# A change to a kernel

A Trainium2 kernel in raw Bass. Each change is traced through the code before it is run; then its result is given, and at the end why.

## The inputs

The reference program's inputs, by name, type and shape:

~~~text
x: float32 [4, 1024, 1024]
fside_BxSx1_0: float32 [4, 1024, 1]
cond_2048: float32 [4, 1024]
L0_ffn_G: float32 [1024, 8]
L0_ffn_gate_w: float32 [8, 128, 1024]
L0_ffn_up_w: float32 [8, 128, 1024]
L0_ffn_down_w: float32 [8, 1024, 128]
L0_ffn_lora_A: float32 [8, 16, 1024]
L0_ffn_lora_B: float32 [8, 1024, 16]
~~~

## The kernel

This version passes the check below. Parts that the changes do not touch are left out, as marked.

~~~python
from contextlib import ExitStack
import concourse.bass as bass
from concourse import mybir
ALU = mybir.AluOpType
ACT = mybir.ActivationFunctionType
AX = mybir.AxisListType
F32 = mybir.dt.float32
F16 = mybir.dt.float16
BF16 = mybir.dt.bfloat16
I32 = mybir.dt.int32
U32 = mybir.dt.uint32
P = 128
CREDIT = 1
# ... lines 14 to 22 left out
LOW_LIFT = 2.0 ** 11
RANGE = 2.0 ** 14
ROUTE_LIFT = 2.0 ** 12
def build(nc, x, side, cond, G, gate_w, up_w, down_w, lora_A, lora_B, out):
    B, S, H = x.shape
    E, F, _ = gate_w.shape
    R = lora_A.shape[1]
    C = S // P
    HT = H // P
    NJ = 2 * E + 1
    LORA = 2 * E
    NK = E + 1
    HALVES = 2
    TOK = S // HALVES
    CH = C // HALVES
    SLOTS = HALVES * NK
    N2 = H // TOK
    OUTS = C * N2
    PARTS = 3
# ... lines 42 to 54 stand in the diff
        def ps(name, shape, dt=F32):
            return ctx.enter_context(nc.psum_tensor(name, shape, dt))
        def sem(name):
            return ctx.enter_context(nc.semaphore(name))
# ... lines 59 to 61 left out
        wd_parts = sb("wd_parts", [P, NK, 2, H], F16)
        maskT = sb("maskT", [P, HT, S], F16)
        mask = sb("mask", [P, NV], F16)
        v = sb("v", [P, C, S], F32)
        gated = sb("gated", [P, 2, NK, TOK], F16)
        t_row = sb("t_row", [P, S], F32)
        stage = sb("stage", [P, 2, H], F32)
        act_out = sb("act_out", [P, 2, TOK], F32)
        ones = sb("ones", [P, P], F32)
        neg_half = sb("neg_half", [P, P], F32)
        ident = sb("ident", [P, P], F16)
# ... lines 73 to 93 stand in the diff
        top_at = rt_part(2, U32)
# ... lines 95 to 116 stand in the diff
        po = ps("po", [P, N2, TOK])
        pwb = ps("pwb", [P, TOK])
        pm = ps("pm", [P, TOK])
        scores = pm[:, 0:C * PARTS * E].rearrange("p (c k e) -> p c e k", c=C, k=PARTS)
        total = pm[:, 200:201]
        wT_ps = pm[0:PARTS * E, TOK // 2:TOK].bitcast(F16)
        turn_ps = [b[:, :].bitcast(F16).rearrange("p (t k) -> p t k", t=HT) for b in (pm, pwb)]
        w_banks = [b.bitcast(F16).rearrange("p (t k) -> p t k", t=HT)
# ... lines 125 to 139 stand in the diff
            sem(n) for n in ("threshold_ready", "dve_counted", "act_counted", "summed"))
        mask_ready, v_free, v_whole, mask_turned, maskT_ready = (
            sem(n) for n in ("mask_ready", "v_free", "v_whole", "mask_turned", "maskT_ready"))
        scores_ready, logits_ready, probs_ready, route_ready, route_turned, route_stored = (
            sem(n) for n in ("scores_ready", "logits_ready", "probs_ready", "route_ready",
                             "route_turned", "route_stored"))
        gate_up_done, act_done, route_spread, routed, high_ready, gated_ready = (
            sem(n) for n in ("gate_up_done", "act_done", "route_spread", "routed", "high_ready",
                             "gated_ready"))
        down_done, out_added = sem("down_done"), sem("out_added")
        residual_landed = [sem(f"residual_landed{i}") for i in range(2)]
        batch_written = sem("batch_written")
        out_stored = [sem(f"out_stored{i}") for i in range(2)]
        x_rows = x.rearrange("b (p c) h -> b p c h", c=C)
        out_rows = out.rearrange("b (p c) h -> b p c h", c=C)
        side_rows = side.rearrange("b (p c) o -> b p (c o)", c=C)
# ... lines 156 to 196 stand in the diff
            def body(b):
                def load_residual(i):
                    sp.dma_start(stage[:, i % 2, :], x_rows[b][:, i, :]).then_inc(
# ... lines 200 to 202 left out
                for i in range(C):
                    sp.wait_ge(out_added, CREDIT + OUTS * b + N2 * (i + 1))
                    sp.dma_start(out_rows[b][:, i, :], stage[:, i % 2, :]).then_inc(
                        out_stored[i % 2], 16)
                    if i + 2 < C:
                        sp.wait_ge(out_stored[i % 2], 64 * b + 16 * (i // 2 + 1))
                        load_residual(i + 2)
                for i in range(2):
                    sp.wait_ge(out_stored[i], 64 * b + 64)
                sp.sem_inc(batch_written, 1)
            with sp.Fori(0, B) as b:
# ... lines 214 to 221 stand in the diff
            nc.gpsimd.memset(neg_ones, -1.0)
            nc.gpsimd.memset(tiny, FLT_TINY)
            nc.gpsimd.memset(ident32, 0.0)
# ... lines 225 to 256 left out
            def diagonal(n):
                pool.wait_ge(v_scaled, C * (n + 1))
                pool.sem_inc(v_whole, 1)
# ... lines 260 to 264 left out
            def one_bit(a, c_, d_):
                nc.gpsimd.tensor_scalar(c_, a, TO_POWER, 1.0, ALU.mult, ALU.mult)
                pool.drain()
                nc.gpsimd.tensor_tensor(d_, c_, a, ALU.subtract)
# ... lines 269 to 317 stand in the diff
            pe.sem_inc(w_turned, CREDIT)
            pe.sem_inc(down_turned, CREDIT)
            pe.wait_ge(consts_ready, 1)
            def sum_partitions(n, k, shared):
                pe.wait_ge(dve_counted, SUMS * n + k + 1)
                if shared:
                    pe.wait_ge(act_counted, act_counts(n, k))
                last = pe.matmul(total, ones[:, :], dve_cnt, start=True, stop=not shared)
# ... lines 326 to 331 stand in the diff
                    pe.wait_ge(hi_cut, 2 * e + i + 1)
                    for t in range(HT):
# ... lines 334 to 348 stand in the diff
                if c >= 2:
                    pe.wait_ge(maskT_ready, C * n + c - 1)
                for t in range(HT):
# ... lines 352 to 378 stand in the diff
                                         maskT[:, t, c * P:(c + 1) * P],
                                         g_parts[:, t, :, :].rearrange("p k e -> p (k e)"),
                                         start=(t == 0), stop=(t == HT - 1))
                last.then_inc(scores_ready, 1)
                def first_layer(tile, bank, half):
                    for t in range(HT):
                        for w in (w1_hi, w1_lo):
                            last = pe.matmul(bank, w[:, t, tile, :],
# ... lines 387 to 389 left out
                    return last
                def spread_route(half, k):
                    pe.wait_ge(route_stored, HALVES * b + half + 1)
# ... lines 393 to 398 stand in the diff
                        pe.wait_ge(routed, CREDIT + SLOTS * b + max(slot - 1, 0))
                        last = first_layer(2 * s, pg[:, slot % 2, :], half)
                        if s == E:
# ... lines 402 to 409 stand in the diff
                            first_layer(2 * s + 1, pu[:, slot % 2, :], half).then_inc(gate_up_done, 1)
# ... lines 411 to 427 stand in the diff
                                if c == 0 and n == 0 and k in (0, NK - 2, NK - 1):
                                    pe.wait_ge(gated_ready, CREDIT + SLOTS * b + NK * half
                                               + max(k + 1, NK - 2))
                                if k == 0 and half == 0 and bank == 0:
                                    pe.wait_ge(wd_cut, NK)
                                tok, col = slice(c * P, (c + 1) * P), slice(n * TOK, (n + 1) * TOK)
                                ends = dict(start=(k == 0), stop=(k == NK - 1))
                                pe.matmul(high, gated[:, 0, k, tok], wd_parts[:, k, 1, col], **ends)
                                pe.matmul(cross, gated[:, 0, k, tok], wd_parts[:, k, 0, col],
                                          start=(k == 0), stop=False)
# ... lines 438 to 464 stand in the diff
                act.wait_ge(diag_done, n + 1)
                act.wait_ge(threshold_ready, act_threshold(n, k))
                nc.scalar.activation(mask[:, DVE_COLS:NV], v_flat[:, DVE_COLS:NV], ACT.Sign,
# ... lines 468 to 523 stand in the diff
                    for s in range(NK):
                        slot = NK * half + s
# ... lines 526 to 530 left out
                        act.wait_ge(gated_ready, CREDIT + SLOTS * b + max(slot - 1, 0))
                        nc.scalar.activation(act_out[:, slot % 2, :], pg[:, slot % 2, :],
                                             ACT.Silu if s < E else ACT.Copy,
                                             scale=descale[:, 2 * s:2 * s + 1]).then_inc(act_done, 1)
# ... lines 535 to 549 stand in the diff
        @block.vector
        def _(dve):
            V = nc.vector
# ... lines 553 to 568 stand in the diff
            def coefficients(n):
                dve.wait_ge(exp_done, C * (n + 1))
                V.reciprocal(coef, row_sum)
                dve.drain()
                V.scalar_tensor_tensor(coef, coef, 1.0 / float(S) ** 0.5, side_t, ALU.mult, ALU.mult)
                dve.drain()
            def scale(n, c):
                V.scalar_tensor_tensor(v[:, c, :], v[:, c, :], coef[:, c:c + 1], t_row[:, :],
                                       ALU.mult, ALU.mult).then_inc(v_scaled, 1)
            def first_threshold(n):
                dve.wait_ge(summed, SUMS * n + 1)
# ... lines 580 to 587 left out
            def next_threshold(n, k, shared):
                dve.wait_ge(summed, SUMS * n + k + 1)
                now, miss = now_pair[:, 0:1], now_pair[:, 1:2]
                V.tensor_scalar(miss, total, (P * ACT_COLS / 2 if shared else 0) - float(K_TOP), None,
                                ALU.add)
                dve.drain()
                for flag, op in ((miss_pos, ALU.is_ge), (miss_neg, ALU.is_lt)):
                    V.tensor_scalar(flag.bitcast(I32), miss.to_broadcast([P, 2]), 0.0, None, op)
                dve.drain()
                V.copy_predicated(lo_pair, miss_pos.bitcast(I32), now_pair)
                V.copy_predicated(hi_pair, miss_neg.bitcast(I32), now_pair)
                dve.drain()
                if k == 1:
                    V.tensor_scalar(gap, miss, SLOPE / K_TOP, -0.4, ALU.mult, ALU.max)
                    V.tensor_scalar(width, miss_pos[:, 0:1].bitcast(I32), 0.002, -0.001,
                                    ALU.mult, ALU.add)
                    dve.drain()
                    V.scalar_tensor_tensor(gap, gap, 1.0, width, ALU.min, ALU.add)
                    dve.drain()
                    V.scalar_tensor_tensor(now, gap, now, now, ALU.mult, ALU.add)
                else:
                    V.tensor_tensor(gap, lo_pair[:, 1:2], hi_pair[:, 1:2], ALU.subtract)
                    V.tensor_tensor(width, hi_pair[:, 0:1], lo_pair[:, 0:1], ALU.subtract)
                    dve.drain()
                    V.reciprocal(gap, gap)
                    dve.drain()
                    V.tensor_tensor(gap, gap, lo_pair[:, 1:2], ALU.mult)
                    dve.drain()
                    V.scalar_tensor_tensor(now, gap, width, lo_pair[:, 0:1], ALU.mult, ALU.add)
            def step(n, k, shared, before_shared):
                if k == 1:
                    first_threshold(n)
                else:
                    next_threshold(n, k - 1, before_shared)
                dve.drain()
                dve.sem_inc(threshold_ready, 1)
                if k == 1:
                    dve.wait_ge(diag_done, n + 1)
# ... lines 626 to 636 stand in the diff
                                  cnt[32 * q:32 * (q + 1), :].to_broadcast([32, 32]))
# ... lines 638 to 643 left out
            def general_mask(n):
# ... lines 645 to 649 left out
                with dve.Fori(0, 32):
# ... lines 651 to 659 left out
                    V.tensor_scalar(mask[:, :], v_flat, cand, None, ALU.is_ge, ALU.add,
                                    accum_out=part_cnt)
# ... lines 662 to 684 left out
                V.tensor_scalar(mask[:, :], v_flat, cand, None, ALU.is_equal, ALU.add,
                                accum_out=eq_cnt)
# ... lines 687 to 702 left out
                for c in range(C):
# ... lines 704 to 707 left out
                    V.scalar_tensor_tensor(tie, table[:, :], quota, tie, ALU.is_le, ALU.mult)
                    dve.drain()
# ... lines 710 to 716 stand in the diff
                with dve.If(missed != 0):
# ... lines 718 to 729 stand in the diff
            V.scalar_tensor_tensor(pair, sides[:, :, 0], W_LIFT * W_LIFT, sides[:, :, 1],
                                   ALU.mult, ALU.mult)
            dve.drain()
# ... lines 733 to 741 stand in the diff
            V.tensor_scalar(miss_pos, top_bounds, TO_POWER, None, ALU.mult)
            dve.drain()
            V.tensor_tensor(miss_neg, miss_pos, top_bounds, ALU.subtract)
# ... lines 745 to 750 left out
            V.tensor_copy(down_scale, bounds[:, 1:2]).then_inc(scales_ready, 1)
# ... lines 752 to 754 left out
            V.tensor_scalar(sides[:, :, 1], sides[:, :, 1], gate_scale, None, ALU.mult)
# ... lines 756 to 767 stand in the diff
                dve.drain()
# ... lines 769 to 774 left out
                V.tensor_tensor(logits, logits, top8[:, :, 0:1].to_broadcast([P, C, E]),
                                ALU.subtract).then_inc(logits_ready, 1)
# ... lines 777 to 789 left out
                for part in range(PARTS):
                    last = V.tensor_copy(w_parts[:, :, part, :], rest)
# ... lines 792 to 812 left out
            def add_output(b, bank):
                tile, n = bank // N2, bank % N2
                dve.wait_ge(down_done, OUTS * b + bank + 1)
                if n == 0:
                    dve.wait_ge(residual_landed[tile % 2], 64 * b + 16 * (tile // 2 + 1))
                part = stage[:, tile % 2, n * TOK:(n + 1) * TOK]
                half = bank // (CH * N2)
                V.scalar_tensor_tensor(part, pu[:, (n + half) % 2, :], low_scale, part,
                                       ALU.mult, ALU.add)
                dve.drain()
# ... lines 823 to 857 stand in the diff
            body(B - 1, False)
# ... lines 859 to 879 left out
~~~

## The check

Each version is built for the chip and then run in the instruction-level simulator with its race detector on. The run must end, and the outputs must be finite and agree with the reference within bounds. A version can fail by a data race, a semaphore race, a deadlock, NaN or inf, wrong values, a read of memory that it has not written, or a refusal by the build. The simulator fills memory that was never written with NaN and refuses most reads of bytes that still belong to an earlier tile.

## Change 1, to the kernel above

~~~diff
--- before.py
+++ after.py
@@ -42,13 +42,19 @@
     NV = C * S
     ACT_COLS = NV - DVE_COLS
     STEPS = SEARCH_STEPS
-    ALONE = 5
-    SUMS = STEPS + 2
+    ALONE = E
+    AHEAD = 2
+    SMALL = 152
+    SUMS = STEPS + 1
     assert F == P and E * R == P and E == 8 and TOK == 512 and C == 8 and N2 == 2
-    SLOT_SCALE = {1: (0, 1), 2: (2, 3), 3: (4, 5), 4: (6, 7)}
-    SLOT_STEP = {5: 1, 6: 2, 7: 3, 8: 4}
-    BANK_STEP = {0: 5, 1: 6, 2: 7, 3: 8, 4: 9, 5: 10}
-    MASK_BANK, CHECK_BANK = 6, 7
+    PLACES = NK + CH * N2
+    EXPS_AT = {0: (0, 1, 2), 1: (3, 4, 5), 2: (6, 7)}
+    SCALE_AT = {3: (0, 1, 2, 3), 4: (4, 5, 6, 7)}
+    STEP_AT = {5: 1, **{9 + 2 * i: i + 2 for i in range(STEPS - 2)}}
+    MASK_AT = {PLACES + NK + i: i for i in range(2)}
+    CHECK_AT = max(MASK_AT) + 2
+    TURN_AT = {CHECK_AT + 1 + i: (2 * i, 2 * i + 1) for i in range(CH)}
+    assert max(STEP_AT) + 2 <= min(MASK_AT)
     with ExitStack() as ctx:
         def sb(name, shape, dt):
             return ctx.enter_context(nc.sbuf_tensor(name, shape, dt))
@@ -73,21 +79,28 @@
         pick = sb("pick", [PARTS * E, NK, P], F16)
         wT = sb("wT", [PARTS * E, TOK], F16)
         w_parts = sb("w_parts", [P, C, PARTS, E], F16)
-        small = sb("small", [P, 132], F32)
+        small = sb("small", [P, SMALL], F32)
         v_flat = v[:, :, :].rearrange("p c s -> p (c s)")
         w_stage = maskT[:, :, :].rearrange("p a b -> p (a b)").bitcast(F32).rearrange(
             "p (n k) -> p n k", n=4)
         wd_whole = wd_parts[:, :, :, :].rearrange("p k a h -> p (k a h)").bitcast(F32).rearrange(
             "p (k h) -> p k h", k=NK)
         gated_flat = gated[:, :, :, :].rearrange("p a k t -> p (a k t)")
+        upper = gated_flat[:, 4 * H:8 * H].bitcast(F32).rearrange("p (n k) -> p n k", n=2)
+        unused = gated_flat[:, 8 * H:9 * H]
+        raw = [[w_stage[:, 0, :], w_stage[:, 1, :], w_stage[:, 2, :]],
+               [w_stage[:, 3, :], upper[:, 0, :], upper[:, 1, :]]]
         half_hi = [gated_flat[:, i * H:(i + 1) * H] for i in range(2)]
         half_lo = [gated_flat[:, (2 + i) * H:(3 + i) * H] for i in range(2)]
         stage_flat = stage[:, :, :].rearrange("p a b -> p (a b)")
         ident32 = stage_flat[:, 0:P]
         g_raw = stage_flat[:, P:P + HT * E].rearrange("p (a e) -> p a e", a=HT)
         g_rest = stage_flat[:, 2 * P:2 * P + HT * E].rearrange("p (a e) -> p a e", a=HT)
-        wd_high = stage_flat.bitcast(F16).rearrange("p (n h) -> p n h", h=H)
         rt = act_out[:, :, :].rearrange("p a b -> p (a b)")
+        def down_whole(k):
+            if isinstance(k, int) and k >= NK - AHEAD:
+                return (stage_flat[:, H:2 * H], rt)[k - (NK - AHEAD)]
+            return wd_whole[:, bass.ds(k + AHEAD, 1), :].rearrange("p o h -> p (o h)")
         def rt_part(i, dt=F32):
             return rt[:, i * C * E:(i + 1) * C * E].bitcast(dt).rearrange("p (c e) -> p c e", c=C)
         logits, top8, prob, onehot, rest = (rt_part(i) for i in (0, 1, 3, 4, 5))
@@ -95,22 +108,24 @@
         cells = [0]
         def cell(n=1):
             cells[0] += n
-            assert cells[0] <= 132
+            assert cells[0] <= SMALL
             return small[:, cells[0] - n:cells[0]]
         descale = cell(NJ + 1)
         expert_no = cell(E)
         neg_max, row_sum, coef, side_t = cell(C), cell(C), cell(C), cell(C)
         z_route = cell(C)
-        dve_cnt, act_cnt = cell(), cell()
+        dve_cnts, act_cnt = cell(2), cell()
+        dve_cnt = dve_cnts[:, 0:1]
         lo_pair, hi_pair, now_pair = cell(2), cell(2), cell(2)
         miss_pos, miss_neg = cell(2), cell(2)
         gap, width, t_sum, miss_all = cell(), cell(), cell(), cell()
         w_sum, w_c, w_d, w_scale = cell(2), cell(2), cell(2), cell(2)
         bit, code, cand, flip, keep = cell(), cell(), cell(), cell(), cell()
         part_cnt, all_cnt, eq_cnt, quota, carry, gt_all = (cell() for _ in range(6))
-        neg_ones, tiny = cell(), cell()
+        neg_ones, tiny = cell(2), cell(2)
         bounds, top_bounds = cell(2), cell(2)
         pair = cell(E)
+        wd_sums = cell(NK)
         gate_scale, down_scale, out_scale, low_scale = (cell() for _ in range(4))
         pg = ps("pg", [P, 2, TOK])
         pu = ps("pu", [P, 2, TOK])
@@ -125,15 +140,17 @@
                    for b in (pg[:, 0, :], pg[:, 1, :], pu[:, 0, :], pu[:, 1, :])]
         down_bank = po[:, :, :].rearrange("p a b -> p (a b)").rearrange("p (t k) -> p t k", t=HT)
         x_landed = [sem(f"x_landed{c}") for c in range(C)]
+        x0_landed = [sem(f"x0_landed{c}") for c in range(C)]
+        t0_landed, side0_landed = sem("t0_landed"), sem("side0_landed")
         t_landed, side_landed, g_landed = sem("t_landed"), sem("side_landed"), sem("g_landed")
-        w_landed = [sem(f"w_landed{i}") for i in range(3)]
+        w_landed = [[sem(f"w_landed{par}_{i}") for i in range(3)] for par in range(2)]
         consts_ready = sem("consts_ready")
         w_summed, w_scaled, hi_cut, w_cut = (sem(n) for n in ("w_summed", "w_scaled", "hi_cut", "w_cut"))
         w_turned, down_turned, w_stored = sem("w_turned"), sem("down_turned"), sem("w_stored")
         g_cut = sem("g_cut")
-        bounds_ready, bounds_spread, scales_ready, wd_scaled, wd_high_cut, wd_cut, wd_summed = (
+        bounds_ready, bounds_spread, scales_ready, wd_scaled, wd_high_cut, wd_cut = (
             sem(n) for n in ("bounds_ready", "bounds_spread", "scales_ready", "wd_scaled",
-                             "wd_high_cut", "wd_cut", "wd_summed"))
+                             "wd_high_cut", "wd_cut"))
         max_ready, exp_done, v_scaled, diag_done = (
             sem(n) for n in ("max_ready", "exp_done", "v_scaled", "diag_done"))
         threshold_ready, dve_counted, act_counted, summed = (
@@ -156,41 +173,46 @@
         down_rows = down_w.rearrange("e (t p) f -> e p t f", p=P)
         lora_B_rows = lora_B.rearrange("e (t p) r -> p t e r", p=P)
         lora_A_rows = lora_A.rearrange("e r h -> (e r) h")
-        def load_batch(q, n):
-            q.dma_start(side_t, side_rows[n]).then_inc(side_landed, 16)
-            q.dma_start(t_row[:, :], cond_rows(n)).then_inc(t_landed, 16)
+        def load_batch(q, n, side_sem, t_sem, x_sems):
+            q.dma_start(side_t, side_rows[n]).then_inc(side_sem, 16)
+            q.dma_start(t_row[:, :], cond_rows(n)).then_inc(t_sem, 16)
             for c in range(C):
-                q.dma_start(v[:, c, :], x_rows[n][:, c, :]).then_inc(x_landed[c], 16)
+                q.dma_start(v[:, c, :], x_rows[n][:, c, :]).then_inc(x_sems[c], 16)
         def cond_rows(n):
             return cond[n].partition_broadcast(P)
         def act_counts(n, k):
-            first = STEPS - ALONE
             if isinstance(n, int) and n == 0:
                 return k - ALONE
-            return first + STEPS * (n - 1) + k
+            return STEPS - 1 - ALONE + (STEPS - 1) * (n - 1) + k
         block = ctx.enter_context(nc.Block())
         @block.sync
         def _(sp):
+            load_batch(sp, 0, side0_landed, t0_landed, x0_landed)
             sp.dma_start(g_raw, G.rearrange("(t p) e -> p t e", p=P)).then_inc(g_landed, 16)
-            def load_weights(e, lora):
-                sp.wait_ge(w_cut, CREDIT + 2 * e)
+            def load_weights(e, par, lora, first):
+                tiles, landed = raw[par], w_landed[par]
+                if not first:
+                    sp.wait_ge(w_cut, 2 * (e - 1))
                 if lora:
-                    sp.dma_start(w_stage[:, 0, :], lora_A_rows).then_inc(w_landed[0], 16)
+                    sp.dma_start(tiles[0], lora_A_rows).then_inc(landed[0], 16)
                 else:
-                    sp.dma_start(w_stage[:, 0, :], gate_w[e]).then_inc(w_landed[0], 16)
-                    sp.dma_start(w_stage[:, 1, :], up_w[e]).then_inc(w_landed[1], 16)
-                sp.wait_ge(down_turned, CREDIT + e)
-                tile = w_stage[:, 2, :]
+                    sp.dma_start(tiles[0], gate_w[e]).then_inc(landed[0], 16)
+                    sp.dma_start(tiles[1], up_w[e]).then_inc(landed[1], 16)
+                if not first:
+                    sp.wait_ge(down_turned, CREDIT + e - 1)
                 if lora:
                     for t in range(HT):
-                        sp.dma_start(tile[:, t * P:(t + 1) * P].rearrange("p (e r) -> p e r", e=E),
-                                     lora_B_rows[:, t]).then_inc(w_landed[2], 16)
+                        sp.dma_start(tiles[2][:, t * P:(t + 1) * P].rearrange("p (e r) -> p e r", e=E),
+                                     lora_B_rows[:, t]).then_inc(landed[2], 16)
                 else:
-                    sp.dma_start(tile.rearrange("p (t f) -> p t f", t=HT),
-                                 down_rows[e]).then_inc(w_landed[2], 16)
-            with sp.Fori(0, E) as e:
-                load_weights(e, False)
-            load_weights(E, True)
+                    sp.dma_start(tiles[2].rearrange("p (t f) -> p t f", t=HT),
+                                 down_rows[e]).then_inc(landed[2], 16)
+            for e in range(2):
+                load_weights(e, e, False, True)
+            with sp.Fori(1, E // 2) as i:
+                for par in range(2):
+                    load_weights(2 * i + par, par, False, False)
+            load_weights(E, 0, True, False)
             sp.wait_ge(down_turned, CREDIT + NK)
             sp.wait_ge(g_cut, 1)
             sp.wait_ge(wd_cut, NK)
@@ -214,8 +236,6 @@
                 body(b)
         @block.gpsimd
         def _(pool):
-            load_batch(pool, 0)
-            pool.sem_inc(w_cut, CREDIT)
             nc.gpsimd.memset(ones[:, :], 1.0)
             nc.gpsimd.memset(neg_half[:, :], -0.5)
             nc.gpsimd.memset(ident[:, :], 0.0)
@@ -269,49 +289,50 @@
                 pool.drain()
                 nc.gpsimd.tensor_tensor(a, c_, d_, ALU.subtract)
                 pool.drain()
-            def cut(e, i):
-                s, c_, d_, sc = (a[:, i:i + 1] for a in (w_sum, w_c, w_d, w_scale))
-                pool.wait_ge(w_summed, 2 * e + i + 1)
-                nc.gpsimd.tensor_tensor(s, s, tiny, ALU.add)
+            def find_scales(e, par, n_tiles):
+                s, c_, d_, sc, one, low_end = (
+                    a[:, 0:n_tiles] for a in (w_sum, w_c, w_d, w_scale, neg_ones, tiny))
+                pool.wait_ge(w_summed, 2 * e + n_tiles)
+                nc.gpsimd.tensor_tensor(s, s, low_end, ALU.add)
                 pool.drain()
                 nc.gpsimd.tensor_scalar(s, s, 1.0 / W_LIFT, 1.0, ALU.mult, ALU.mult)
                 pool.drain()
                 one_bit(s, c_, d_)
-                nc.gpsimd.tensor_tensor(sc, s, neg_ones, ALU.pow)
+                nc.gpsimd.tensor_tensor(sc, s, one, ALU.pow)
+                nc.gpsimd.tensor_copy(descale[:, bass.ds(2 * e, n_tiles)], s)
                 pool.drain()
                 one_bit(sc, c_, d_)
-                nc.gpsimd.tensor_copy(descale[:, bass.ds(2 * e + i, 1)], s)
-                nc.gpsimd.tensor_scalar(w_stage[:, i, :], w_stage[:, i, :], sc, 1.0,
-                                        ALU.mult, ALU.mult).then_inc(w_scaled, 1)
-            def low(e, i):
-                pool.wait_ge(hi_cut, 2 * e + i + 1)
-                nc.gpsimd.tensor_tensor(half_lo[i], w_stage[:, i, :], half_hi[i],
-                                        ALU.subtract).then_inc(w_cut, 1)
-            def cut_weights(e, n_tiles):
                 for i in range(n_tiles):
-                    cut(e, i)
+                    nc.gpsimd.tensor_scalar(raw[par][i], raw[par][i], sc[:, i:i + 1], 1.0,
+                                            ALU.mult, ALU.mult).then_inc(w_scaled, 1)
+            def cut_low(e, par, n_tiles):
+                pool.wait_ge(w_turned, CREDIT + 4 * e)
                 for i in range(n_tiles):
-                    if i == 0:
-                        pool.wait_ge(w_turned, CREDIT + 4 * e)
-                    low(e, i)
-            with pool.Fori(0, E // 2) as e:
-                cut_weights(e, 2)
+                    pool.wait_ge(hi_cut, 2 * e + i + 1)
+                    nc.gpsimd.tensor_tensor(half_lo[i], raw[par][i], half_hi[i],
+                                            ALU.subtract).then_inc(w_cut, 1)
+            def cut_expert(e, par, next_tiles):
+                cut_low(e, par, 2)
+                find_scales(e + 1, 1 - par, next_tiles)
+            find_scales(0, 0, 2)
             diagonal(0)
-            with pool.Fori(E // 2, E) as e:
-                cut_weights(e, 2)
-            cut_weights(E, 1)
+            with pool.Fori(0, E // 2 - 1) as i:
+                for par in range(2):
+                    cut_expert(2 * i + par, par, 2)
+            cut_expert(E - 2, 0, 2)
+            cut_expert(E - 1, 1, 1)
+            cut_low(E, 0, 1)
             pool.wait_ge(bounds_ready, 1)
-            pool.wait_ge(wd_summed, 1)
             nc.gpsimd.partition_all_reduce(top_bounds, bounds, P,
                                            bass.bass_isa.ReduceOp.max).then_inc(bounds_spread, 1)
             pool.wait_ge(scales_ready, 1)
             for k in range(NK):
-                nc.gpsimd.tensor_scalar(wd_whole[:, k, :], wd_whole[:, k, :], down_scale, LOW_LIFT,
+                nc.gpsimd.tensor_scalar(down_whole(k), down_whole(k), down_scale, LOW_LIFT,
                                         ALU.mult, ALU.mult).then_inc(wd_scaled, 1)
             with pool.Fori(1, B) as n:
                 pool.wait_ge(mask_ready, n)
                 pool.sem_inc(v_free, 1)
-                load_batch(pool, n)
+                load_batch(pool, n, side_landed, t_landed, x_landed)
                 diagonal(n)
         @block.tensor
         def _(pe):
@@ -326,6 +347,11 @@
                 if shared:
                     last = pe.matmul(total, neg_half[:, :], act_cnt, start=False, stop=True)
                 last.then_inc(summed, 1)
+            def sum_mask(n):
+                pe.wait_ge(dve_counted, SUMS * n + STEPS + 1)
+                pe.matmul(total, ones[:, :], dve_cnts[:, 0:1], start=True, stop=False)
+                pe.matmul(total, ones[:, :], dve_cnts[:, 1:2], start=False, stop=True).then_inc(
+                    summed, 1)
             def turn_weights(e, n_tiles):
                 pe.wait_ge(w_stored, CREDIT + 5 * e)
                 for i in range(n_tiles):
@@ -334,15 +360,15 @@
                         last = pe.transpose(w_banks[2 * i][:, t, :],
                                             half_hi[i][:, t * P:(t + 1) * P], ident[:, :])
                     last.then_inc(w_turned, 1)
-                    pe.wait_ge(w_cut, CREDIT + 2 * e + i + 1)
+                    pe.wait_ge(w_cut, 2 * e + i + 1)
                     for t in range(HT):
                         last = pe.transpose(w_banks[2 * i + 1][:, t, :],
                                             half_lo[i][:, t * P:(t + 1) * P], ident[:, :])
                     last.then_inc(w_turned, 1)
-            def turn_down(e, landed):
-                pe.wait_ge(w_landed[2], landed)
+            def turn_down(par, landed):
+                pe.wait_ge(w_landed[par][2], landed)
                 for t in range(HT):
-                    last = pe.transpose(down_bank[:, t, :], w_stage[:, 2, t * P:(t + 1) * P], ident32)
+                    last = pe.transpose(down_bank[:, t, :], raw[par][2][:, t * P:(t + 1) * P], ident32)
                 last.then_inc(down_turned, 1)
             def turn_mask(n, c):
                 pe.wait_ge(mask_ready, n + 1)
@@ -352,27 +378,28 @@
                     last = pe.transpose(turn_ps[c % 2][:, t, :],
                                         mask[:, c * S + t * P:c * S + (t + 1) * P], ident[:, :])
                 last.then_inc(mask_turned, 1)
-            with pe.Fori(0, E // 2) as e:
-                turn_weights(e, 2)
-                turn_down(e, 16 * (e + 1))
             sum_partitions(0, 0, False)
-            with pe.Fori(E // 2, E) as e:
-                turn_weights(e, 2)
-                turn_down(e, 16 * (e + 1))
-                sum_partitions(0, e - (E // 2 - 1), False)
+            with pe.Fori(0, E // 2 - 1) as i:
+                for par in range(2):
+                    turn_weights(2 * i + par, 2)
+                    turn_down(par, 16 * (i + 1))
+                    sum_partitions(0, 2 * i + par + 1, False)
+            turn_weights(E - 2, 2)
+            turn_down(0, 16 * (E // 2))
+            sum_partitions(0, ALONE - 1, False)
+            turn_weights(E - 1, 2)
+            turn_down(1, 16 * (E // 2))
             turn_weights(E, 1)
-            turn_down(E, 16 * (E + HT))
+            turn_down(0, 16 * (E // 2 + HT))
             sum_partitions(0, ALONE, False)
-            for k in range(ALONE + 1, STEPS + 1):
+            for k in range(ALONE + 1, STEPS):
                 sum_partitions(0, k, True)
-            sum_partitions(0, STEPS + 1, False)
+            sum_mask(0)
             for c in range(C):
                 turn_mask(0, c)
             pe.wait_ge(g_cut, 1)
             def body(b, more):
                 pe.wait_ge(maskT_ready, C * (b + 1))
-                if more:
-                    sum_partitions(b + 1, 0, False)
                 for c in range(C):
                     for t in range(HT):
                         last = pe.matmul(pm[:, c * PARTS * E:(c + 1) * PARTS * E],
@@ -393,6 +420,15 @@
                     pe.wait_ge(routed, CREDIT + SLOTS * b + NK * half + k)
                     pe.matmul(pwb[:, :], pick[:, k, :], wT[:, :], start=True,
                               stop=True).then_inc(route_spread, 1)
+                def prepare(place):
+                    if not more:
+                        return
+                    if place == 1:
+                        sum_partitions(b + 1, 0, False)
+                    if place - 1 in STEP_AT:
+                        sum_partitions(b + 1, STEP_AT[place - 1], True)
+                    if place == max(MASK_AT) + 1:
+                        sum_mask(b + 1)
                 for half in range(HALVES):
                     for s in range(NK):
                         slot = NK * half + s
@@ -402,8 +438,6 @@
                             last.then_inc(gate_up_done, 1)
                         if s >= 1:
                             spread_route(half, s - 1)
-                        if more and half == 0 and s - 1 in SLOT_STEP:
-                            sum_partitions(b + 1, SLOT_STEP[s - 1], True)
                         if s == 0:
                             pe.wait_ge(out_added, CREDIT + OUTS * b + CH * N2 * half)
                         if s < E:
@@ -411,17 +445,21 @@
                         if s == 0:
                             pe.wait_ge(route_ready, b + 1)
                             if more and half == 1:
-                                pe.wait_ge(mask_ready, b + 2)
+                                pe.wait_ge(threshold_ready, (STEPS - 1) * (b + 1) + STEP_AT[PLACES])
                             for c in range(CH):
                                 last = pe.transpose(
                                     wT_ps[:, c * P:(c + 1) * P],
                                     w_parts[:, half * CH + c, :, :].rearrange("p k e -> p (k e)"),
                                     ident[:, :])
                             last.then_inc(route_turned, 1)
+                        prepare(PLACES * half + s)
                     spread_route(half, E)
                     for c in range(CH):
                         for n in range(N2):
                             bank = CH * N2 * half + N2 * c + n
+                            if more:
+                                for t in TURN_AT.get(PLACES * half + NK + N2 * c + n, ()):
+                                    turn_mask(b + 1, t)
                             pe.wait_ge(out_added, CREDIT + OUTS * b + max(bank - 1, 0))
                             high, cross = po[:, n, :], pu[:, (n + half) % 2, :]
                             for k in range(NK):
@@ -438,27 +476,16 @@
                                 last = pe.matmul(cross, gated[:, 1, k, tok], wd_parts[:, k, 1, col],
                                                  start=False, stop=(k == NK - 1))
                             last.then_inc(down_done, 1)
-                            if not more:
-                                continue
-                            if half == 0:
-                                k_at = bank - 1
-                                if k_at == -1:
-                                    sum_partitions(b + 1, max(SLOT_STEP.values()), True)
-                                elif k_at in BANK_STEP:
-                                    sum_partitions(b + 1, BANK_STEP[k_at], True)
-                                elif k_at == MASK_BANK:
-                                    sum_partitions(b + 1, STEPS + 1, False)
-                            else:
-                                turn_mask(b + 1, bank - CH * N2)
+                            prepare(PLACES * half + NK + N2 * c + n)
             with pe.Fori(0, B - 1) as b:
                 body(b, True)
             body(B - 1, False)
         @block.scalar
         def _(act):
             act.sem_inc(w_stored, CREDIT)
-            def exponentials(n):
-                for c in range(C):
-                    act.wait_ge(max_ready, 2 * n + c // CH + 1)
+            def exponentials(n, chunks):
+                for c in chunks:
+                    act.wait_ge(max_ready, C * n + c + 1)
                     nc.scalar.activation(v[:, c, :], v[:, c, :], ACT.Exp, bias=neg_max[:, c:c + 1],
                                          accum_out=row_sum[:, c:c + 1]).then_inc(exp_done, 1)
             def count(n, k):
@@ -468,56 +495,74 @@
                                      bias=now_pair[:, 0:1], scale=-1.0,
                                      accum_out=act_cnt).then_inc(act_counted, 1)
             def act_threshold(n, k):
-                return STEPS * n + k
+                return (STEPS - 1) * n + k
             def store_mask(n, c):
                 act.wait_ge(mask_turned, C * n + c + 1)
                 nc.scalar.copy(maskT[:, :, c * P:(c + 1) * P], turn_ps[c % 2]).then_inc(maskT_ready, 1)
-            def cut_high(e, n_tiles):
+            def sum_rows(e, par, landed, n_tiles, stored):
                 for i in range(n_tiles):
-                    act.wait_ge(w_landed[i], 16 * (e + 1))
-                    if i == 0:
-                        act.wait_ge(w_turned, CREDIT + 4 * e)
-                    nc.scalar.activation(half_hi[i], w_stage[:, i, :], ACT.Abs,
+                    act.wait_ge(w_landed[par][i], landed)
+                    if i == 1:
+                        act.wait_ge(w_summed, 2 * e + 1)
+                    elif stored is not None:
+                        act.wait_ge(w_stored, stored)
+                    nc.scalar.activation(unused, raw[par][i], ACT.Abs,
                                          accum_out=w_sum[:, i:i + 1]).then_inc(w_summed, 1)
+            def cut_high(e, par, n_tiles):
+                act.wait_ge(w_turned, CREDIT + 4 * e)
                 for i in range(n_tiles):
                     act.wait_ge(w_scaled, 2 * e + i + 1)
-                    nc.scalar.copy(half_hi[i], w_stage[:, i, :]).then_inc(hi_cut, 1)
-            def store_weights(e, n_tiles):
+                    nc.scalar.copy(half_hi[i], raw[par][i]).then_inc(hi_cut, 1)
+            def store_weights(e, n_tiles, summed_rows):
                 for i in range(n_tiles):
                     for j, w in enumerate((w1_hi, w1_lo)):
                         act.wait_ge(w_turned, CREDIT + 4 * e + 2 * i + j + 1)
                         nc.scalar.copy(w[:, :, bass.ds(2 * e + i, 1), :].rearrange("p t o k -> p t (o k)"),
                                        w_banks[2 * i + j]).then_inc(w_stored, 1)
                 act.wait_ge(down_turned, CREDIT + e + 1)
-                nc.scalar.copy(wd_whole[:, bass.ds(e, 1), :].rearrange("p o h -> p (o h)"),
-                               po[:, :, :].rearrange("p a b -> p (a b)")).then_inc(w_stored, 1)
-            exponentials(0)
-            with act.Fori(0, E) as e:
-                cut_high(e, 2)
-                store_weights(e, 2)
-            cut_high(E, 1)
-            store_weights(E, 1)
-            for k in range(ALONE + 1, STEPS + 1):
+                act.wait_ge(w_summed, summed_rows)
+                whole = po[:, :, :].rearrange("p a b -> p (a b)")
+                nc.scalar.activation(unused, whole, ACT.Abs, accum_out=wd_sums[:, bass.ds(e, 1)])
+                nc.scalar.copy(down_whole(e), whole).then_inc(w_stored, 1)
+            exponentials(0, range(C))
+            def cut_expert(e, par, landed, next_tiles):
+                cut_high(e, par, 2)
+                sum_rows(e + 1, 1 - par, landed, next_tiles, CREDIT + 5 * e)
+                store_weights(e, 2, 2 * (e + 1) + next_tiles)
+            sum_rows(0, 0, 16, 2, None)
+            with act.Fori(0, E // 2 - 1) as i:
+                for par in range(2):
+                    cut_expert(2 * i + par, par, 16 * (i + 1 + par), 2)
+            cut_expert(E - 2, 0, 16 * (E // 2), 2)
+            cut_expert(E - 1, 1, 16 * (E // 2 + 1), 1)
+            cut_high(E, 0, 1)
+            store_weights(E, 1, NJ)
+            for k in range(ALONE + 1, STEPS):
                 count(0, k)
-            nc.scalar.activation(gated_flat, wd_whole.rearrange("p k h -> p (k h)"), ACT.Abs,
-                                 accum_out=bounds[:, 1:2]).then_inc(wd_summed, 1)
             def down_high(k):
                 act.wait_ge(wd_scaled, k + 1)
-                if k >= 4:
-                    act.wait_ge(wd_cut, k - 3)
-                nc.scalar.activation(wd_high[:, k % 4, :], wd_whole[:, k, :], ACT.Copy,
+                if k >= AHEAD:
+                    act.wait_ge(wd_cut, k - AHEAD + 1)
+                nc.scalar.activation(wd_parts[:, k, 1, :], down_whole(k), ACT.Copy,
                                      scale=1.0 / LOW_LIFT).then_inc(wd_high_cut, 1)
+            down_high(0)
             for c in range(C):
                 store_mask(0, c)
-                down_high(c)
-            down_high(C)
+                down_high(c + 1)
             def cut_gated(b, slot, s):
                 act.wait_ge(routed, CREDIT + SLOTS * b + slot + 1)
                 nc.scalar.activation(gated[:, 0, s, :], act_out[:, slot % 2, :], ACT.Copy,
                                      scale=1.0 / LOW_LIFT).then_inc(high_ready, 1)
             def body(b, more):
-                if more:
-                    exponentials(b + 1)
+                def prepare(place):
+                    if not more:
+                        return
+                    if place in EXPS_AT:
+                        exponentials(b + 1, EXPS_AT[place])
+                    if place in STEP_AT:
+                        count(b + 1, STEP_AT[place])
+                    for c in TURN_AT.get(place, ()):
+                        store_mask(b + 1, c)
                 act.wait_ge(logits_ready, b + 1)
                 nc.scalar.activation(prob, logits, ACT.Exp).then_inc(probs_ready, 1)
                 for half in range(HALVES):
@@ -535,15 +580,10 @@
                         if s == 0:
                             act.wait_ge(route_turned, HALVES * b + half + 1)
                             nc.scalar.copy(wT[:, :], wT_ps).then_inc(route_stored, 1)
-                        if more and half == 0 and s in SLOT_STEP:
-                            count(b + 1, SLOT_STEP[s])
+                        prepare(PLACES * half + s)
                     cut_gated(b, NK * half + E, E)
-                    if more and half == 0:
-                        for bank in BANK_STEP:
-                            count(b + 1, BANK_STEP[bank])
-                    if more and half == 1:
-                        for c in range(C):
-                            store_mask(b + 1, c)
+                    for bank in range(CH * N2):
+                        prepare(PLACES * half + NK + bank)
             with act.Fori(0, B - 1) as b:
                 body(b, True)
             body(B - 1, False)
@@ -553,16 +593,21 @@
             dve.sem_inc(gated_ready, CREDIT)
             dve.sem_inc(routed, CREDIT)
             dve.sem_inc(out_added, CREDIT)
-            dve.wait_ge(consts_ready, 1)
-            def maxima(n):
-                for c in range(C):
-                    dve.wait_ge(x_landed[c], 16 * (n + 1))
-                    last = V.tensor_reduce(neg_max[:, c:c + 1], v[:, c, :], AX.X, ALU.max, negate=True)
-                    if c % CH == CH - 1:
-                        last.then_inc(max_ready, 1)
+            def maxima(n, chunks):
+                for c in chunks:
+                    if isinstance(n, int):
+                        dve.wait_ge(x0_landed[c], 16)
+                    else:
+                        dve.wait_ge(x_landed[c], 16 * n)
+                    V.tensor_reduce(neg_max[:, c:c + 1], v[:, c, :], AX.X, ALU.max,
+                                    negate=True).then_inc(max_ready, 1)
             def side_sum(n):
-                dve.wait_ge(side_landed, 16 * (n + 1))
-                dve.wait_ge(t_landed, 16 * (n + 1))
+                if isinstance(n, int):
+                    dve.wait_ge(side0_landed, 16)
+                    dve.wait_ge(t0_landed, 16)
+                else:
+                    dve.wait_ge(side_landed, 16 * n)
+                    dve.wait_ge(t_landed, 16 * n)
                 V.tensor_reduce(dve_cnt, side_t, AX.X, ALU.add,
                                 apply_absolute_value=True).then_inc(dve_counted, 1)
                 V.tensor_reduce(t_sum, t_row[:, :], AX.X, ALU.add, apply_absolute_value=True)
@@ -626,11 +671,15 @@
                 cols = DVE_COLS if shared else NV
                 V.tensor_scalar(mask[:, 0:cols], v_flat[:, 0:cols], now_pair[:, 0:1], None,
                                 ALU.is_ge, ALU.add, accum_out=dve_cnt).then_inc(dve_counted, 1)
-            def make_mask(n):
-                next_threshold(n, STEPS, True)
-                dve.drain()
-                V.tensor_scalar(mask[:, :], v_flat, lo_pair[:, 0:1], None,
-                                ALU.is_ge, ALU.add, accum_out=dve_cnt).then_inc(dve_counted, 1)
+            def make_mask(n, part):
+                if part == 0:
+                    next_threshold(n, STEPS - 1, True)
+                    dve.drain()
+                cols = slice(part * NV // 2, (part + 1) * NV // 2)
+                last = V.tensor_scalar(mask[:, cols], v_flat[:, cols], now_pair[:, 0:1], None,
+                                       ALU.is_ge, ALU.add, accum_out=dve_cnts[:, part:part + 1])
+                if part == 1:
+                    last.then_inc(dve_counted, 1)
             def spread(cnt, table):
                 for q in range(4):
                     V.tensor_copy(table[0:32, P + 32 * q:P + 32 * (q + 1)],
@@ -710,7 +759,7 @@
                     V.scalar_tensor_tensor(tie, v[:, c, :], cand, tie, ALU.is_gt, ALU.add)
                     dve.drain()
             def check_mask(n):
-                dve.wait_ge(summed, SUMS * n + STEPS + 2)
+                dve.wait_ge(summed, SUMS * n + STEPS + 1)
                 V.tensor_scalar(miss_all, total, -float(K_TOP), None, ALU.add)
                 dve.drain()
                 missed = dve.value_load(miss_all[0:1, :].bitcast(I32))
@@ -718,12 +767,13 @@
                     general_mask(n)
                 dve.drain()
                 dve.sem_inc(mask_ready, 1)
-            maxima(0)
             side_sum(0)
+            maxima(0, range(C))
+            dve.wait_ge(consts_ready, 1)
             coefficients(0)
             for c in range(C):
                 scale(0, c)
-            for k in range(1, STEPS + 1):
+            for k in range(1, STEPS):
                 step(0, k, k > ALONE, k - 1 > ALONE)
             dve.wait_ge(w_scaled, NJ)
             sides = descale[:, 0:2 * E].rearrange("p (e i) -> p e i", i=2)
@@ -733,9 +783,12 @@
             V.tensor_reduce(bounds[:, 0:1], pair, AX.X, ALU.max)
             dve.drain()
             V.scalar_tensor_tensor(bounds[:, 0:1], descale[:, LORA:NJ], W_LIFT, bounds[:, 0:1],
-                                   ALU.mult, ALU.max).then_inc(bounds_ready, 1)
-            make_mask(0)
-            check_mask(0)
+                                   ALU.mult, ALU.max)
+            dve.wait_ge(w_stored, CREDIT + 5 * E + 3)
+            V.tensor_reduce(bounds[:, 1:2], wd_sums, AX.X, ALU.max)
+            dve.drain()
+            dve.sem_inc(bounds_ready, 1)
+            make_mask(0, 0)
             dve.wait_ge(bounds_spread, 1)
             V.tensor_scalar(top_bounds, top_bounds, FLT_TINY, 1.0 / RANGE, ALU.max, ALU.mult)
             dve.drain()
@@ -756,12 +809,13 @@
             V.tensor_scalar(descale[:, LORA:NJ], descale[:, LORA:NJ], gate_scale, None, ALU.mult)
             dve.drain()
             dve.sem_inc(scales_ready, 1)
+            make_mask(0, 1)
+            check_mask(0)
             for k in range(NK):
                 dve.wait_ge(wd_high_cut, k + 1)
-                V.scalar_tensor_tensor(wd_parts[:, k, 0, :], wd_high[:, k % 4, :], -LOW_LIFT,
-                                       wd_whole[:, k, :], ALU.mult, ALU.add)
-                dve.drain()
-                V.tensor_copy(wd_parts[:, k, 1, :], wd_high[:, k % 4, :]).then_inc(wd_cut, 1)
+                V.scalar_tensor_tensor(wd_parts[:, k, 0, :], wd_parts[:, k, 1, :], -LOW_LIFT,
+                                       down_whole(k), ALU.mult, ALU.add).then_inc(wd_cut, 1)
+            dve.drain()
             def route(b):
                 dve.wait_ge(scores_ready, b + 1)
                 V.tensor_reduce(logits, scores, AX.X, ALU.add)
@@ -823,35 +877,34 @@
                 V.scalar_tensor_tensor(part, po[:, n, :], out_scale, part,
                                        ALU.mult, ALU.add).then_inc(out_added, 1)
             def body(b, more):
-                if more:
-                    side_sum(b + 1)
-                    maxima(b + 1)
+                def prepare(place):
+                    if not more:
+                        return
+                    if place == 0:
+                        side_sum(b + 1)
+                    if place in EXPS_AT:
+                        maxima(b + 1, EXPS_AT[place])
+                    if place == min(SCALE_AT):
+                        coefficients(b + 1)
+                    for c in SCALE_AT.get(place, ()):
+                        scale(b + 1, c)
+                    if place in STEP_AT:
+                        step(b + 1, STEP_AT[place], True, True)
+                    if place in MASK_AT:
+                        make_mask(b + 1, MASK_AT[place])
+                    if place == CHECK_AT:
+                        check_mask(b + 1)
                 route(b)
                 for half in range(HALVES):
                     for s in range(NK):
-                        if more and half == 0:
-                            if s == min(SLOT_SCALE):
-                                coefficients(b + 1)
-                            for c in SLOT_SCALE.get(s, ()):
-                                scale(b + 1, c)
                         if s >= 1:
                             gate(b, half, s - 1)
-                        if more and half == 0 and s in SLOT_STEP:
-                            step(b + 1, SLOT_STEP[s], True, True)
-                        if s >= 1:
                             gate_low(b, half, s - 1)
+                        prepare(PLACES * half + s)
                     gate(b, half, E)
                     gate_low(b, half, E)
                     for j in range(CH * N2):
-                        if more and half == 0:
-                            if j in BANK_STEP:
-                                step(b + 1, BANK_STEP[j], True, True)
-                            if j == MASK_BANK:
-                                make_mask(b + 1)
-                            if j == CHECK_BANK:
-                                add_output(b, j)
-                                check_mask(b + 1)
-                                continue
+                        prepare(PLACES * half + NK + j)
                         add_output(b, CH * N2 * half + j)
             with dve.Fori(0, B - 1) as b:
                 body(b, True)
~~~

### Trace

1. Hunks in order.
- Constants: `ALONE`=E=8, `SUMS`=STEPS+1, and place tables with `PLACES`=9+8=17.
- Buffers: `raw`, `upper`, `unused` on `gated`; `down_whole` on `wd_parts`, `stage`, `act_out`; `small` 132→152 cells.
- Semaphores: `x0_landed`, `t0_landed`, `side0_landed` added; `w_landed` per parity; `wd_summed` dropped.
- SP: batch 0 and two-parity weight loads.
- Pool: `find_scales`, `cut_low`, `down_whole` scaling.
- PE: `sum_mask`, reordered setup, `prepare`, `turn_mask` at new places.
- ACT: `sum_rows`, `wd_sums`, `down_high` straight into `wd_parts`, `prepare`.
- DVE: per-chunk `maxima`, split `make_mask`, single-write weight cut, `prepare`.

2. Tables. The old `BANK_STEP` ended at step 10, so STEPS=10. The new `STEP_AT` is {5:1, 9:2, 11:3, 13:4, 15:5, 17:6, 19:7, 21:8, 23:9}. `MASK_AT` is 26, 27; `CHECK_AT` is 29; `TURN_AT` is 30..33. The assertion reads 25 <= 26. `STEP_AT[PLACES]` exists and is 6.

3. Counts per batch. `dve_counted` rises by 1 side + 9 steps + 1 mask = 11 = SUMS, and `summed` likewise. `sum_mask` and `check_mask` both wait for 11n+11. `act_counts(0, 9)`=1; for n=1, k=1 it is 1+0+1=2, matching one ACT count in batch 0. `threshold_ready` rises 9 per batch, as `act_threshold` says. These agree.

4. Cells: 18+8+32+8+3+6+4+4+8+5+6+4+4+8+9+4 = 131, below 152. `gated` holds 2·9·512=9216 fp16=9H: halves 0..4H, `upper` 4H..8H (two fp32 tiles of H), `unused` 8H..9H. `w_stage` has four tiles. All fit.

5. Can a weight load overwrite a tile still read? Load e waits `w_cut >= 2*(e-1)`, so experts 0..e-2 are cut, and then `down_turned >= CREDIT + e - 1`, so the same experts are turned. Parity e last belonged to e-2. For lora (e=8) that is expert 6, parity 0. Landing values: `sum_rows` for expert 1 waits 16 on parity 1; expert 2 waits 32 on parity 0; expert 7 waits 64; lora waits 80. `turn_down(0, 16*(4+8))` counts four loads plus eight lora pieces. No later DMA on a semaphore is issued before its earlier wait is met. Closed.

6. Does setup lock up? Expert e:
- ACT `cut_high(e)` needs `w_scaled` 2e+2 from the pool's `find_scales(e)`.
- ACT `sum_rows(e+1)` needs only the landing.
- The pool's `cut_low(e)` needs `hi_cut`, and its `find_scales(e+1)` needs `w_summed` 2e+4.
- PE's low transposes need `w_cut` 2e+2.
- ACT `store_weights(e)` needs `w_turned` and `down_turned`.

PE's sum e+1 needs DVE step e+1, whose first wait is `diag_done`; the pool runs `diagonal(0)` after `find_scales(0)`, which needs only ACT work that precedes nothing of PE. No cycle appears. Expert 7 passes 1 as `next_tiles`, so lora waits 17 on both sides.

7. Is `w_sum` overwritten while the pool uses it? ACT waits `w_scaled` for both tiles of e before `sum_rows(e+1)`. That increment follows the `descale` copy and the drain. The writes into `unused` are ordered by `w_stored` CREDIT+5e, `w_summed` 2e+1 and `summed_rows`. `wd_sums` is written before the copy that increments `w_stored`; the Trainium skill gives ScalarE a strict FIFO. DVE waits CREDIT+5·8+3: 40 plus two lora copies and one down copy. That closes the reduction.

8. `down_whole`: k=0..6 sits in slots 2..8, k=7 in `stage` H:2H, k=8 in `rt`. H is 1024, and `ident32`, `g_raw`, `g_rest` lie below H. ACT writes `wd_parts[:, k, 1, :]`, where slot k held whole k-2. `act.wait_ge(wd_cut, k - AHEAD + 1)` requires k-1 cuts, so cut k-2 is finished. DVE writes the other half only after `wd_high_cut`. Slots 0 and 1 are never a source. SP's residual waits `wd_cut` NK, and DVE uses `rt` in `route` only after its cut loop. Closed. The new bound is the largest row sum of one k, still at least every magnitude, so fp16 stays in range.

9. Does the tail of setup stall? DVE raises `bounds_ready` after step 9 and `w_stored`, both independent of the pool's all-reduce. Next come `make_mask(0,0)`, the scales, `make_mask(0,1)` and the check. The code between the mask parts writes `miss_pos` and `top_bounds`, not `now_pair` or `dve_cnts`. ACT's `down_high(0)` and `(1)` need only the pool; `down_high(2)` needs cut 0, after `check_mask(0)`, whose PE sum waits for nothing from ACT after `count(0, 9)`. No cycle.

10. The mask now uses `now_pair` rather than `lo_pair`. Could an exact hit be lost? With lo's miss 0, `gap` becomes 0 after the multiply, so `now` = 0·width+lo = lo. Other misses take `general_mask`. Its omitted lines are not judged.

11. Body, half 0. DVE place 0 does `side_sum` and maxima 0..2; ACT exponentials follow at places 0..2; DVE at 3 waits `exp_done` 8(n+1), met by ACT place 2 before slot 3. PE takes sum 0 at place 1, after `spread_route` waited `route_stored`, so ACT's read of `wT_ps` in bank `pm` is finished. DVE reads `total` at place 5. Step 1 is counted by ACT at 5 and summed by PE at 6; step 2 starts on DVE at 9.

12. Middle, place 17: can PE's transposes into `pm` meet DVE's read of `total`? Sum 5 is made at PE place 16, and DVE step 6 at 17 reads it. PE waits `threshold_ready` 9(b+1)+6, raised after that read and a drain. DVE reaches place 17 once `down_done` for bank 7 is given, before PE's wait. ACT's copy of `wT_ps` precedes `route_stored`, which PE awaits before sum 6 at 18. Collision and deadlock both close.

13. Half 1: step 9 at 23, sum at 24, mask parts on DVE at 26 and 27. PE's bank at place 28 is index 10 and waits for nine outputs; DVE has added 8+2=10 by then. `sum_mask` follows that bank, and DVE waits for it at place 29 before adding bank 11. PE's `turn_mask` at 30 waits `mask_ready`, set before that addition. The `pwb` gates and `total` reads are finished. Chunks 2 upward wait `maskT_ready`, raised by ACT at matching places. PE's first-layer reads of `maskT` precede the transposes, and matmuls complete in program order per the Trainium skill.

14. Batch loads: batch 0 has its own semaphores and later ones wait 16·n. The pool reloads `v`, `t_row`, `side_t` after `mask_ready` n. `mask` is rewritten at place 5 after `route(b)` waited `scores_ready`, later than all transposes of b. `max_ready` is 8 per batch.

15. Weighing: no count, alias or wait was found broken. The riskiest new access is `wT_ps` and `total` sharing `pm` at place 17, closed by the `threshold_ready` wait; next is `wd_parts` written in place, closed by `wd_cut`. Residual risk lies in the omitted `general_mask` lines. The forecast is a pass.

Verdict before the run: it passes the check (chance of passing: 80 in 100).

### Result

The version passed the check.

## Why change 1 passed

A near version was refused by the build:

~~~text
ValueError: I-316: Engine Pool is invalid for TensorScalarPtr instruction. Must be DVE. A scalar_tensor_tensor runs only on the Vector engine (DVE), and the compiler refuses the program. Use nc.vector.scalar_tensor_tensor
  line 239, in build: @block.gpsimd
  line 323, in _: cut_expert(2 * i + par, par, 2)
  line 317, in cut_expert: cut_low(e, par, 2)
  line 313, in cut_low: nc.gpsimd.scalar_tensor_tensor(half_lo[i], raw[par][i], w_scale[par][:, i:i + 1],
~~~

From that version to this one (the hunks that bear on the fault; 11 others are left out):

~~~diff
--- before.py
+++ after.py
@@ -305,13 +303,13 @@
                 pool.drain()
                 one_bit(sc, c_, d_)
-                pool.sem_inc(w_scaled, 1)
+                for i in range(n_tiles):
+                    nc.gpsimd.tensor_scalar(raw[par][i], raw[par][i], sc[:, i:i + 1], 1.0,
+                                            ALU.mult, ALU.mult).then_inc(w_scaled, 1)
             def cut_low(e, par, n_tiles):
                 pool.wait_ge(w_turned, CREDIT + 4 * e)
                 for i in range(n_tiles):
                     pool.wait_ge(hi_cut, 2 * e + i + 1)
-                    pool.sem_inc(low_begun, 1)
-                    nc.gpsimd.scalar_tensor_tensor(half_lo[i], raw[par][i], w_scale[par][:, i:i + 1],
-                                                   half_hi[i], ALU.mult, ALU.subtract).then_inc(
-                                                       w_cut, 1)
+                    nc.gpsimd.tensor_tensor(half_lo[i], raw[par][i], half_hi[i],
+                                            ALU.subtract).then_inc(w_cut, 1)
             def cut_expert(e, par, next_tiles):
                 cut_low(e, par, 2)
~~~

The place nearest to a break is the Pool's low cut. The near version scaled and subtracted there in one `nc.gpsimd.scalar_tensor_tensor`, and the build refused it: "Engine Pool is invalid for TensorScalarPtr instruction. Must be DVE". The deciding rule comes from that message.

The passing version splits the work. `find_scales` scales in place, `nc.gpsimd.tensor_scalar(raw[par][i], raw[par][i], sc[:, i:i + 1], 1.0,`, and `cut_low` only subtracts, `nc.gpsimd.tensor_tensor(half_lo[i], raw[par][i], half_hi[i],`. The kernel before change 1 used these two Pool forms in `cut` and `low`.

The split makes order matter, since ACT must copy scaled tiles. `act.wait_ge(w_scaled, 2 * e + i + 1)` stands before the `half_hi` copy, and the Pool's `pool.wait_ge(hi_cut, 2 * e + i + 1)` before the subtraction, so both read finished data. One shared `w_scale` suffices: by the time `find_scales(e + 1)` rewrites it, `hi_cut` has shown that expert e's scaling ended.

The near run was refused while being built, so it says nothing about the other lines; their behaviour in that version is not run.

On a chip. No chip run of this version is shown, and a pass in the simulator leaves that open.

The trace in hindsight. The forecast was right, but no step tested which instructions the Pool accepts, the near version's fault. The orders it closed in steps 5, 7, 8, 12 and 13 hold when recounted.

Step 6: "whose first wait is `diag_done`" is false. Step 1 first waits `summed` 1 in `first_threshold`, later steps in `next_threshold`; `sum_partitions(0, 0, False)` meets the first, so no cycle follows. "ACT `sum_rows(e+1)` needs only the landing" is false too: it also waits for `w_stored` and `w_summed`, as step 7 says; ACT raises both itself earlier, so the conclusion stands.

Step 9: "ACT's `down_high(0)` and `(1)` need only the pool" is false. `down_high(1)` follows `store_mask(0, 0)`, which waits for `mask_turned`, hence for `check_mask(0)`. That check needs nothing from it.

Step 1 puts `raw` on `gated`; four of its six tiles lie in `w_stage`, on `maskT`, and only the two of `upper` in `gated`. Step 2's STEPS=10 was inferred, as `SEARCH_STEPS` is left out. Step 10 leaned on the partly unseen `general_mask`; the pass settles the simulated result only.

To carry over. When a change moves or fuses arithmetic on the Pool, check each instruction form against what that engine accepts (`scalar_tensor_tensor` is refused there), then check that a split version orders the in-place write before its readers on other engines.
